# A change to a kernel

A Trainium2 kernel in raw Bass. Each change is traced through the code before it is run; then its result is given, and at the end why.

## The inputs

The reference program's inputs, by name, type and shape:

~~~text
L0_attn_x: float32 [2, 2048, 256]
L0_attn_qkv_w: float32 [256, 768]
L0_attn_qkv_b: float32 [768]
L0_attn_out_w: float32 [256, 256]
L0_attn_out_b: float32 [256]
L0_ffn_g1: float32 [256]
L0_ffn_be1: float32 [256]
L0_ffn_mix_w: float32 [256, 256]
L0_ffn_mix_b: float32 [256]
L0_ffn_g2: float32 [256]
L0_ffn_be2: float32 [256]
L0_ffn_router_w: float32 [256, 8]
L0_ffn_w1: float32 [8, 256, 1024]
L0_ffn_b1: float32 [8, 1024]
L0_ffn_w2: float32 [8, 1024, 256]
L0_ffn_b2: float32 [8, 256]
~~~

## The kernel

This version passes the check below. Parts that the changes do not touch are left out, as marked.

~~~python
import concourse.bass as bass
from concourse import mybir
from contextlib import ExitStack
F32 = mybir.dt.float32
BF16 = mybir.dt.bfloat16
I32 = mybir.dt.int32
U32 = mybir.dt.uint32
ALU = mybir.AluOpType
ACT = mybir.ActivationFunctionType
AX = mybir.AxisListType
B, S, D = 2, 2048, 256
H, HD = 16, 16
E, F = 8, 1024
P = 128
BH = B * H
T = B * S
NT = T // P
KT = S // P
QC = S // 512
KC = D // P
GT = 4
GROUPS = NT // GT
PARTS = 3
Q_ORDER = (0, 0, 0, 1, 1, 2)
K_ORDER = (0, 1, 2, 0, 1, 0)
# ... lines 26 to 29 left out
QUAD = 4
UNITS = H // QUAD
# ... lines 32 to 35 left out
EARLY_GROUPS = GROUPS - 2
# ... lines 37 to 40 left out
    def sb(self, name, shape, dtype):
        return self.stack.enter_context(self.nc.sbuf_tensor(name, shape, dtype))
# ... lines 43 to 47 left out
    def __init__(self, engine, sem, base=0):
        self.engine, self.sem, self.base, self.n = engine, sem, base, 0
# ... lines 50 to 53 left out
def project(nc, dram, keep, hi_all):
    with ExitStack() as stack:
# ... lines 56 to 58 left out
        room = keep["w1_place"]
# ... lines 60 to 68 left out
        XT = 4
        xT = room[:, 0:XT * KC * 512].rearrange("p (u k n) -> p u k n", u=XT, k=KC)
        x_in = room[:, 2 * slot_words:2 * slot_words + 2 * GT * D].rearrange("p (u a n) -> p u a n", u=2, a=GT)
        lower_at = 2 * slot_words + 2 * GT * D
        lower_words = 4 * (PARTS - 1) * 256
        lower = [place.bitcast(BF16).rearrange("p (k t n) -> p k t n", k=4, t=PARTS - 1) for place in (
            room[:, lower_at:lower_at + lower_words], m.sb("qk_lower_odd", [P, lower_words], F32)[:, :])]
        rest = room[:, 3 * slot_words:3 * slot_words + 4 * 512].rearrange("p (k n) -> p k n", k=4)
        squares_at = 3 * slot_words + 4 * 512
        squares = room[:, squares_at:squares_at + 2 * 4 * 256].bitcast(BF16).rearrange("p (u k n) -> p u k n", u=2, k=4)
        select = m.sb("select", [P, KC, 4, 32], BF16)
        key_sum = m.sb("key_sum", [P, KC, GROUPS], F32)
        mean = m.sb("bd_mean", [P, B, KC], F32)
        key_mean = m.sb("bd_key_mean", [P, B, KC, 32], BF16)
        longest_in = m.sb("bd_longest_in", [P, GROUPS], F32)
# ... lines 84 to 99 left out
        loaded_w = m.sem("pj_loaded_w")
# ... lines 101 to 114 left out
        x_turned = m.sem("pj_x_turned")
        xT_ready = [m.sem(f"pj_xT_ready{i}") for i in range(KC)]
# ... lines 117 to 139 left out
        identity, v_all = keep["identity"], keep["v_all"]
        V_EARLY = QC
        def tokens(g):
            return slice(g * 512, (g + 1) * 512)
        with nc.Block() as block:
            @block.sync
            def _(sp):
                def load_x(g):
                    if g >= 2:
                        sp.wait_ge(x_turned, KC * (g - 1))
                    sp.dma_start(x_in[:, g % 2, :, :], x_rows[tokens(g), :].rearrange("(a p) n -> p a n", p=P)
                                 ).then_inc(loaded_x[g % 2], 16)
                def store_parts(g):
                    b, c = g // QC, g % QC
# ... lines 154 to 161 left out
                def store_negmid(b):
                    sp.wait_ge(negmid_ready, b + 1)
                    for c in range(QC):
# ... lines 165 to 168 left out
                sp.dma_start(raw[:, 0:KC, :], dram["qkv_w"].rearrange("(s p) n -> p s n", p=P)).then_inc(loaded_w, 16)
                load_x(0)
                sp.dma_start(raw[:, KC, :], dram["qkv_b"].partition_broadcast(P)).then_inc(loaded_b, 16)
                load_x(1)
# ... lines 173 to 177 left out
                for g in range(GROUPS):
                    if g + 2 < GROUPS:
                        load_x(g + 2)
                    if g:
                        store_parts(g - 1)
                    if g == QC + 1:
                        for ft in range(2, 4):
                            for u in range(2):
                                sp.wait_ge(stored[u][ft], 32 * (QC // 2))
                    if g > QC:
                        first = 2 * (g - QC - 1)
                        load_k(sp, dram, keep, 0, 0, range(first, first + 2))
                    if g == GROUPS - 1:
# ... lines 191 to 193 left out
                        sp.wait_ge(k_squared, 2 * QC)
                        sp.wait_ge(stored_mid, 16 * (1 + QC))
                        load_q_rows(sp, dram, keep, 0, 0, 0)
                store_parts(GROUPS - 1)
                store_negmid(1)
                for ft in range(4):
                    for u in range(2):
                        sp.wait_ge(stored[u][ft], 32 * (GROUPS // 2))
                sp.wait_ge(stored_mid, 16 * (1 + B * QC))
            @block.gpsimd
            def _(pool):
                g_ = nc.gpsimd
                for tile in (keep["identity"], keep["identity16"]):
                    g_.memset(tile[:, :], 0.0).then_inc(filled, 1)
                pool.wait_ge(filled, 2)
                for tile in (keep["identity"], keep["identity16"]):
# ... lines 210 to 222 left out
                for g in range(GROUPS):
# ... lines 224 to 239 left out
            def _(act):
# ... lines 241 to 244 left out
                def copy_xT(g, kc):
                    act.wait_ge(x_turned, KC * g + kc + 1)
                    nc.scalar.activation(xT[:, g % XT, kc, :], p_x[kc][:, :], ACT.Identity).then_inc(xT_ready[kc], 1)
# ... lines 248 to 267 left out
                for g in range(2):
                    for kc in range(KC):
                        copy_xT(g, kc)
                act.wait_ge(bias_ready, 1)
                for g in range(GROUPS):
                    if g == QC + 2:
# ... lines 274 to 284 left out
                    if g + 2 < GROUPS:
                        copy_xT(g + 2, 0)
                root(1)
            @block.vector
            def _(dve):
# ... lines 290 to 298 left out
                dve.wait_ge(loaded_w, 16)
# ... lines 300 to 328 left out
                def add_v(g, i):
                    b, c = g // QC, g % QC
# ... lines 331 to 336 left out
                def read_norms(g):
                    b, c = g // QC, g % QC
# ... lines 339 to 342 left out
                def find_longest(b):
                    dve.wait_ge(norms_read, 2 * QC * (b + 1))
                    v.tensor_reduce(longest[:, b:b + 1], longest_in[:, b * QC:(b + 1) * QC], AX.X, ALU.max
                                    ).then_inc(longest_ready, 1)
                    bounding.then(v.tensor_reduce(mean[:, b, :], key_sum[:, :, b * QC:(b + 1) * QC], AX.X, ALU.add))
# ... lines 348 to 363 left out
                for g in range(GROUPS):
# ... lines 365 to 368 left out
                    if g == QC + 1:
# ... lines 370 to 372 left out
                    if g == QC + 2:
                        set_middle(0)
                    if g + 2 < GROUPS:
                        dve.wait_ge(x_turned, KC * (g + 2) + 2)
                        v.tensor_copy(xT[:, (g + 2) % XT, 1, :], p_x[1][:, :]).then_inc(xT_ready[1], 1)
# ... lines 378 to 382 left out
                read_norms(GROUPS - 1)
# ... lines 384 to 399 left out
            def _(pe):
                def turn_x(g):
                    pe.wait_ge(loaded_x[g % 2], 16 * (g // 2) + 16)
                    for kc in range(KC):
                        if g:
                            pe.wait_ge(xT_ready[kc], g)
                        if g >= 3:
                            pe.wait_ge(norms_read, 2 * (g - 2))
                        for a in range(GT):
                            last = nc.tensor.transpose(p_x[kc][:, a * P:(a + 1) * P],
                                                       x_in[:, g % 2, a, kc * P:(kc + 1) * P], identity[:, :])
                        last.then_inc(x_turned, 1)
                def take_v(g):
                    for kc in range(KC):
                        pe.wait_ge(xT_ready[kc], g + 1)
                    for i in range(2):
                        if g:
                            pe.wait_ge(v_ready, 2 * (g - 1) + i + 1)
                        for a in range(2):
                            tok = (2 * i + a) * P
                            for kc in range(KC):
                                last = nc.tensor.matmul(p_v[i][:, a, :], xT[:, g % XT, kc, tok:tok + P],
                                                        w_v[:, kc, :], start=(kc == 0), stop=(kc == KC - 1))
                        last.then_inc(v_done, 1)
                def take_qk(g, ft):
                    if g:
                        pe.wait_ge(rest_ready, 4 * (g - 1) + ft + 1)
                    for kc in range(KC):
                        pe.wait_ge(xT_ready[kc], g + 1)
                    for kc in range(KC):
                        last = nc.tensor.matmul(p_qk[ft][:, :], w_qk[:, kc, ft, :], xT[:, g % XT, kc, :],
                                                start=(kc == 0), stop=(kc == KC - 1))
                    last.then_inc(qk_done, 1)
                def take_norms(g):
                    turns = min(g + 3, GROUPS)
                    for kc in range(KC):
                        pe.wait_ge(xT_ready[kc], turns)
# ... lines 437 to 446 left out
                def average(b):
# ... lines 448 to 450 left out
                    else:
                        pe.wait_ge(rest_ready, 4 * GROUPS)
                    for kc in range(KC):
                        for c in range(QC):
                            last = nc.tensor.matmul(p_mean[b][32 * c:32 * c + 32, :], key_mean[:, b, kc, :],
                                                    hi_all[:, kc, tokens(b * QC + c)],
# ... lines 457 to 459 left out
                turn_x(0)
                turn_x(1)
# ... lines 462 to 464 left out
                for ft in range(4):
                    last = nc.tensor.transpose(p_qk[0][:, ft * P:(ft + 1) * P], w_qk[:, KC, ft, :], identity[:, :])
                last.then_inc(bias_turned, 1)
                pe.wait_ge(filled, 7)
                for g in range(GROUPS):
# ... lines 470 to 477 left out
                    if g + 2 < GROUPS:
                        turn_x(g + 2)
                    if g == QC + 1:
# ... lines 481 to 485 left out
                take_norms(GROUPS - 1)
# ... lines 487 to 490 left out
                nc.tensor.transpose(p_qk[2][:, 0:P], b_in[:, :], identity[:, :]).then_inc(b1_turned, 1)
# ... lines 492 to 497 left out
def load_head(engine, dram, bh, q_rows, k_rows, loaded):
    for n, (part_q, part_k) in enumerate(zip(Q_ORDER, K_ORDER)):
# ... lines 500 to 502 left out
def maxima(nc, dram, keep):
    with ExitStack() as stack:
# ... lines 505 to 515 left out
        scored = m.sem("mx_scored")
# ... lines 517 to 523 left out
        with nc.Block() as block:
            @block.sync
            def _(sp):
                wide = sp.value_load(keep["wide"][0:1, 0:1], min_val=0, max_val=P)
                with sp.If(wide > 0):
                    sp.sem_inc(stored, 16)
                    sp.sem_inc(parts_turned, 1)
# ... lines 531 to 541 left out
            def _(pe):
                wide = pe.value_load(keep["wide"][0:1, 0:1], min_val=0, max_val=P)
                with pe.If(wide > 0):
                    with pe.Fori(0, BH) as bh:
                        pe.wait_ge(loaded, (bh + 1) * (16 * 12))
                        for qt in range(KT):
                            if qt >= 2:
                                pe.wait_ge(reduced, bh * KT + qt - 1)
                            for c in range(QC):
# ... lines 551 to 553 left out
                            last.then_inc(scored, 1)
# ... lines 555 to 559 left out
            def _(dve):
                wide = dve.value_load(keep["wide"][0:1, 0:1], min_val=0, max_val=P)
                with dve.If(wide > 0):
                    nc.vector.memset(columns[:, :], 0.0)
                    with dve.Fori(0, BH) as bh:
                        steps = Chain(dve, split, bh * 4)
                        for qt in range(KT):
                            dve.wait_ge(scored, bh * KT + qt + 1)
# ... lines 568 to 597 left out
        last = dve.bn_stats(w["stats"][:, a, :], inp[:, a, :])
# ... lines 599 to 614 left out
        last = dve.tensor_scalar(out[:, a, :], inp[:, a, :], w["rstd"][:, a:a + 1], w["shift"][:, a:a + 1],
                                 ALU.mult, ALU.add)
# ... lines 617 to 623 left out
def load_k(sp, dram, keep, b, q, pieces=range(len(K_ORDER))):
    for n in pieces:
        src = dram["qk"][1][K_ORDER[n], (b * H + q * QUAD) * HD:(b * H + (q + 1) * QUAD) * HD, :]
        sp.dma_start(keep["k_rows"][n * HD:(n + 1) * HD, quad(q), :],
                     src.rearrange("(h w) n -> w h n", w=HD)).then_inc(keep["loaded_k"][q], 16)
# ... lines 629 to 637 left out
def attend_route_experts(nc, dram, keep):
    PAIR = 2
    BUFFERS = 3
    NG = KT * QUAD // PAIR
    RING = 6
    NB = UNITS * NG
    NR = UNITS * KT
    LEAD = 2 * KT
    FIRST = (2, 0, 1)
# ... lines 647 to 653 left out
    assert NB % RING == 2 and NB % BUFFERS == 2
    with ExitStack() as stack:
# ... lines 656 to 667 left out
        small = m.ps("at_small", [P, 512])
# ... lines 669 to 688 left out
        both = m.sb("rt_both", [P, GT, E], BF16)
# ... lines 690 to 694 left out
        iota_e = m.sb("rt_iota_e", [P, E], F32)
        lower = m.sb("rt_lower", [P, P], BF16)
        ones = m.sb("rt_ones", [P, P], BF16)
        zero_rows = m.sb("rt_zero_rows", [P, D], F32)
        pad_home = m.sb("rt_pad_home", [P, E, 2], I32)
        spare = m.sb("rt_spare", [P, 1], F32)
        spare_y = m.sb("ex_spare_y", [P, 1], F32)
        spare_a = m.sb("at_spare_a", [P, 1], F32)
        spare_v = m.sb("rt_spare_v", [P, 1], F32)
        carry = m.sb("rt_carry", [P, E], F32)
        scratch = {"iota_e": iota_e, "iota_t": m.sb("rt_iota_t", [P, EARLY], F32),
                   "tiles_i": m.sb("rt_tiles_i", [P, E], I32), "row": m.sb("rt_row", [P, EARLY], F32),
                   "passed": m.sb("rt_passed", [P, EARLY, E], F32)}
        scratch.update({n: m.sb("rt_" + n, [P, E], F32) for n in ("count", "tiles", "cum", "cum2", "used")})
        FC = F // P
        W1_RING = 3
        XR = SLOT_TILES
        room = keep["place"]
        at_quad, at_v, at_probs = 2 * S, 2 * S * UNITS, 2 * S * UNITS + probs_at
        w1_at = [at_v + BH * KT * HD // 2, at_v + BH * KT * HD // 2 + KC * F, 0]
        w1_now = [room[:, a:a + KC * F].rearrange("p (s n) -> p s n", s=KC) for a in w1_at]
# ... lines 716 to 730 stand in the diff
        v_copied = m.sem("at_v_copied")
        scored = m.sem("at_scored")
        exp_done = m.sem("at_exp_done")
        weighed = m.sem("at_weighed")
        o_copied = m.sem("at_o_copied")
        den_ready = m.sem("at_den_ready")
        o_normed = m.sem("at_o_normed")
        repacked = [m.sem(f"at_repacked{u}") for u in range(2)]
        small_done = m.sem("at_small_done")
        small_read = m.sem("at_small_read")
        loaded_w = m.sem("rt_loaded_w")
        loaded_x = m.sem("rt_loaded_x")
        constants_ready = m.sem("rt_constants_ready")
        carry_ready = m.sem("rt_carry_ready")
        step = m.sem("rt_step")
        x_biased = m.sem("rt_x_biased")
        norm1_ready = m.sem("rt_norm1_ready")
        total_ready = m.sem("rt_total_ready")
        x2_ready = m.sem("rt_x2_ready")
        kept = m.sem("rt_kept")
        kept_stored = m.sem("rt_kept_stored")
# ... lines 752 to 764 left out
        final = room[:, at_quad:at_quad + NT * D].rearrange("p (a n) -> p a n", a=NT)
# ... lines 766 to 778 left out
        loaded_rows = [m.sem(f"ex_loaded_rows{r}") for r in range(XR)]
        loaded_b2 = m.sem("ex_loaded_b2")
        x_turned = m.sem("ex_x_turned")
        xT_ready = m.sem("ex_xT_ready")
        hidden = m.sem("ex_hidden")
        h_ready = m.sem("ex_h_ready")
# ... lines 785 to 790 left out
        identity = keep["identity"]
        STEPS = 3 * LN_STEPS + 19
        LAST = GROUPS - 1
# ... lines 794 to 799 left out
        def slot(n):
            return n % RING if n < NB - 2 else n % RING + 2
        def held_before(n):
            earlier = [m for m in range(n) if slot(m) == slot(n)]
            return earlier[-1] if earlier else max(m for m in range(NB) if slot(m) == slot(n)) - NB
        def rounds_reading(n):
            before = 0 if n >= 0 else NR
            n = n % NB
            return (n // NG) * KT + n % NG // PAIR + 1 - before
# ... lines 809 to 816 left out
        def first_job(i):
            return (i - 1) * JOBS
        with nc.Block() as block:
            @block.sync
            def _(sp):
                def load_q(b, c, q, unit):
                    sp.wait_ge(scored, unit * NG + NG)
                    load_q_rows(sp, dram, keep, b, c, q)
                def repack(unit):
                    if isinstance(unit, int) and unit < 0:
                        return
                    i, q = unit // UNITS, unit % UNITS
                    sp.wait_ge(o_normed, unit + 1)
                    if i:
                        sp.wait_ge(small_done, (i - 1) * JOBS + 2)
                    for h in range(QUAD):
                        row = (q % 2) * QUAD * HD + h * HD
                        sp.dma_start(heads_T[row:row + HD, q // 2, :], o_sb[q % 2][2 * HD * h:2 * HD * h + HD, :]
                                     ).then_inc(repacked[q % 2], 16)
                def load_x(i):
                    sp.wait_ge(x_biased, i + 1)
                    sp.dma_start(x_in[:, :, :], x_rows[bass.ds(i * 512, 512), :].rearrange("(a p) n -> p a n", p=P)
                                 ).then_inc(loaded_x, 16)
                def keep_sum(i):
                    sp.wait_ge(kept, i + 2)
                    sp.dma_start(dram["rows_out"][bass.ds(i * 512, 512), :].rearrange("(a p) n -> p a n", p=P),
                                 total[:, :, :]).then_inc(kept_stored, 16)
                sp.sem_inc(scored, 2 * NG)
                def load_first_k(q):
                    load_k(sp, dram, keep, 0, q)
                    sp.dma_start(k_rows[ROWS:ROWS_M, quad(q), :], k_rows[ROWS:ROWS_M, quad(0), :]
                                 ).then_inc(loaded_k[q], 16)
                load_first_k(1)
                load_q(0, 0, 1, 1)
                sp.wait_ge(scored, 2 * NG + NG // 2)
                load_first_k(2)
                load_q(0, 0, 2, 2)
                repack(0)
                load_first_k(3)
                load_q(0, 0, 3, 3)
                for dst, src in ((out_w, "out_w"), (mix_w, "mix_w"), (router_w, "router_w")):
                    sp.dma_start(dst[:, :, :], dram[src].rearrange("(s p) n -> p s n", p=P)).then_inc(loaded_w, 16)
                repack(1)
                for k, name in enumerate(rows):
# ... lines 861 to 879 stand in the diff
                    sp.dma_start(w2[:, e, :, :], dram["w2"][e].rearrange("(s p) n -> p s n", p=P)
                                 ).then_inc(loaded_w2, 16)
                def load_rows(i, r):
                    row = sp.value_load(keep["tile_row"][0:1, bass.ds(i, 1)], min_val=0, max_val=E * REGION - P)
                    if not (isinstance(i, int) and i < XR):
                        sp.wait_ge(added, i * 16 - XR * 16 + 16)
                    sp.dma_start(rows_now[:, r, :], dram["rows_in"][bass.ds(row, P), :]).then_inc(loaded_rows[r], 16)
                def load_w1(i, u):
                    e = sp.value_load(keep["tile_expert"][0:1, bass.ds(i, 1)], min_val=0, max_val=E - 1)
                    src = dram["w1"][bass.ds(e, 1), :, :].rearrange("o (s p) n -> p (o s) n", p=P)
                    if not (isinstance(i, int) and i < W1_RING):
                        sp.wait_ge(hidden, i * 2 - W1_RING * 2 + 2)
                    sp.dma_start(w1_now[u][:, :, :], src).then_inc(loaded_w1[u], 16)
                sp.wait_ge(v_copied, QC * UNITS)
                load_w2(E - 2)
                load_w2(E - 1)
                for c in range(1, QC - 1):
                    for q in range(UNITS):
                        load_q(1, c, q, (c + QC) * UNITS + q)
                        repack((c + QC) * UNITS + q - 2)
                    load_x(c + QC)
                    keep_sum(c + QC - 1)
                for q in range(UNITS):
                    load_q(1, QC - 1, q, LAST * UNITS + q)
                    repack(LAST * UNITS + q - 2)
                load_x(LAST)
                load_w2(0)
                load_w2(1)
                sp.wait_ge(scored, 2 * NG + LAST * NB + 2 * NG)
                load_w2(2)
                load_w2(3)
                keep_sum(LAST - 1)
                sp.wait_ge(planned, 1)
                sp.wait_ge(v_copied, GROUPS * UNITS)
                load_w1(0, 0)
                load_w1(1, 1)
                sp.wait_ge(scored, 2 * NG + LAST * NB + 3 * NG)
                load_w2(4)
                load_w2(5)
                repack(GROUPS * UNITS - 2)
# ... lines 920 to 923 left out
                sp.wait_ge(scored, 2 * NG + LAST * NB + NB)
                load_w1(2, 2)
                sp.wait_ge(weighed, GROUPS * NR + LEAD)
                sp.dma_start(b2[:, :, :], dram["b2"].partition_broadcast(P)).then_inc(loaded_b2, 16)
                repack(GROUPS * UNITS - 1)
# ... lines 929 to 936 left out
                keep_sum(LAST)
# ... lines 938 to 950 left out
                sp.wait_ge(sent, GROUPS + 1)
# ... lines 952 to 968 left out
            def _(pool):
# ... lines 970 to 1006 left out
                def end_sending(i):
                    pool.wait_ge(scattered, (i + 1) * (16 * 2 * GT))
                    pool.sem_inc(sent, 1)
                g = nc.gpsimd
                g.memset(ones[:, :], 1.0).then_inc(constants_ready, 1)
                pool.wait_ge(constants_ready, 1)
                g.affine_select(out=lower[:, :], in_=ones[:, :], compare_op=ALU.is_gt, fill=0.0, base=0,
                                pattern=[[1, P]], channel_multiplier=-1).then_inc(constants_ready, 1)
                g.iota(iota_e[:, :], pattern=[[1, E]], base=0, channel_multiplier=0,
                       allow_small_or_imprecise_dtypes=True).then_inc(constants_ready, 1)
                g.iota(scratch["iota_t"][:, :], pattern=[[1, EARLY]], base=0, channel_multiplier=0,
                       allow_small_or_imprecise_dtypes=True).then_inc(constants_ready, 1)
                g.iota(home[:, :, :], pattern=[[0, 2], [P, GT]], base=0, channel_multiplier=1
                       ).then_inc(constants_ready, 1)
                g.iota(pad_home[:, :, :], pattern=[[P, E], [0, 2]], base=2 * T, channel_multiplier=1
                       ).then_inc(constants_ready, 1)
                g.memset(zero_rows[:, :], 0.0).then_inc(constants_ready, 1)
                pool.wait_ge(constants_ready, 7)
                g.memset(pad_home[:, :, 1:2], 0).then_inc(constants_ready, 1)
                pool.wait_ge(v_ones, 2)
                pool.sem_inc(weighed, LEAD)
# ... lines 1028 to 1030 left out
                copy_v(UNITS, (1 // QC, 0))
                pool.wait_ge(loaded_w, 16 * 9)
                pool.sem_inc(kept, 1)
                pool.sem_inc(sent, 1)
                pool.sem_inc(x_biased, 1)
                pool.sem_inc(kept_stored, 16)
                add_bias(0)
                for i in range(1, GROUPS):
                    for q in range(UNITS):
                        if i < LAST or q + 1 < UNITS:
                            copy_v(i * UNITS + q + 1, ((i + (q + 1) // UNITS) // QC, (q + 1) % UNITS))
# ... lines 1042 to 1048 left out
                def finish(i, r):
                    u = r % 2
                    e = pool.value_load(keep["tile_expert"][0:1, bass.ds(i, 1)], min_val=0, max_val=E - 1)
                    pool.wait_ge(x_turned, i + 1)
                    nc.gpsimd.tensor_tensor(biased[:, :], b2[:, bass.ds(e, 1), :].rearrange("p o n -> p (o n)"),
                                            rows_now[:, r, D + 1:D + 2].broadcast_to([P, D]), ALU.mult
# ... lines 1055 to 1059 left out
                    if not (isinstance(i, int) and i == 0):
                        pool.wait_ge(added, i * 16)
                    nc.gpsimd.tensor_tensor(spare_y[:, :], zero_rows[:, 0:1], zero_rows[:, 1:2], ALU.add)
                    nc.gpsimd.indirect_dma_start(
                        out=dram["rows_out"], in_=y[:, u, :], in_offset=None,
                        out_offset=bass.IndirectOffsetOnAxis(ap=rows_now[:, r, D:D + 1].bitcast(U32), axis=0),
# ... lines 1066 to 1082 left out
                pool.wait_ge(kept_stored, 16 * (GROUPS + 1))
# ... lines 1084 to 1090 left out
            def _(act):
                def exponentials(i, routed):
                    for n in range(NB):
                        act.wait_ge(scored, i * NB + scored_before(n) + 2 * NG)
# ... lines 1095 to 1102 left out
                def silu(i, r):
# ... lines 1104 to 1106 left out
                    for fc in range(FC):
                        if fc % (FC // 2) == 0:
                            act.wait_ge(hidden, i * 2 + 1 + fc // (FC // 2))
                        last = nc.scalar.activation(hT[:, u, fc, :], p_h[u][:, fc, :], ACT.Silu,
                                                    bias=keep["b1"][:, bass.ds(e, 1), fc])
                        if fc % (FC // 2) == FC // 2 - 1:
                            last.then_inc(h_ready, 1)
                def copy_xT(i, r):
                    act.wait_ge(x_turned, i + 1)
                    nc.scalar.activation(xT[:, r % 2, :, :], p_x[:, :, :], ACT.Identity).then_inc(xT_ready, 1)
                def scale_y(i, r):
                    u = r % 2
                    act.wait_ge(y_done, i + 3)
                    if not (isinstance(i, int) and i < 2):
                        act.wait_ge(added, i * 16 - 16)
                    nc.scalar.activation(y[:, u, :], p_y[u][:, :], ACT.Identity, scale=rows_now[:, r, D + 1:D + 2]
                                         ).then_inc(y_scaled, 1)
                def tile(turn, r, left):
                    i = turn * XR + r
                    if left > 1:
                        silu(i + 1, (r + 1) % XR)
                    if left > 3:
                        copy_xT(i + 3, (r + 3) % XR)
                    scale_y(i, r)
                nc.scalar.activation(spare_a[:, :], identity[:, 0:1], ACT.Exp)
# ... lines 1132 to 1142 stand in the diff
                    for r in range(XR):
                        tile(turn, r, TILES)
                        if turn * XR + r == ROUTER_AFTER:
                            router(LAST)
                with act.Fori(TAIL_TURNS, EARLY_TURNS - 1) as turn:
                    for r in range(XR):
                        tile(turn, r, TILES)
                act.wait_ge(planned, 2)
                with act.Fori(EARLY_TURNS - 1, TURNS - 1) as turn:
                    for r in range(XR):
                        tile(turn, r, TILES)
                for i in range((TURNS - 1) * XR, TILES):
                    tile(TURNS - 1, i % XR, TILES - i)
                act.wait_ge(step_final, LN_SCALE_STEPS)
                for a in range(BY_ACT * GT):
                    last = nc.scalar.activation(final[:, a, :], final[:, a, :], ACT.Identity,
                                                bias=w_final["shift"][:, a:a + 1], scale=w_final["rstd"][:, a:a + 1])
                    if a % GT == GT - 1:
                        last.then_inc(normed_act, 1)
            @block.tensor
            def _(pe):
                def score(i, n):
                    q, g = n // NG, n % NG
                    if g == 0 or n == 2:
                        pe.wait_ge(loaded_k[q], (i // QC) * (16 * 6) + 16 * (6 if q == 0 else 7))
                        pe.wait_ge(loaded_q[q % 2], i * (2 * 16 * 7) + (q // 2 + 1) * (16 * 7))
                    for s in range(PAIR):
                        kt, h = (g * PAIR + s) // QUAD, (g * PAIR + s) % QUAD
                        for j in range(0, P, 32):
                            last = nc.tensor.matmul(p_s[n % BUFFERS][j:j + 32, s * 512:(s + 1) * 512],
                                                    k_rows[0:ROWS_M, quad(q).start + h, kt * P + j:kt * P + j + 32],
                                                    q_rows[q % 2][0:ROWS_M, h, :], start=True, stop=True)
                    last.then_inc(scored, 1)
                def weigh(i, q, kt):
                    if kt == 0:
                        pe.wait_ge(v_copied, i * UNITS + q + 1)
                        pe.wait_ge(o_copied, i * UNITS + q + 1)
                    for h in range(QUAD):
                        g, s = (kt * QUAD + h) // PAIR, (kt * QUAD + h) % PAIR
                        last = nc.tensor.matmul(p_o[32 * h:32 * h + 32, :], v_one[q % 2][:, h, kt, :],
                                                probs[:, slot(q * NG + g), s * 512:(s + 1) * 512],
                                                start=(kt == 0), stop=(kt == KT - 1))
                    last.then_inc(weighed, 1)
                def turn(src, kc, job):
                    pe.wait_ge(small_read, job + 1)
                    for a in range(GT):
                        last = nc.tensor.transpose(small[:, a * P:(a + 1) * P], src[:, a, kc * P:(kc + 1) * P],
                                                   keep["identity"][:, :])
# ... lines 1191 to 1196 left out
                def product(weights, moved, tiles, width, job, pieces):
                    for piece in pieces:
                        n, kc = piece // KC, piece % KC
                        a = tiles[n]
                        if piece == 0:
                            pe.wait_ge(small_read, job + 1)
                        last = quarters(small[:, n * width:(n + 1) * width], moved[:, kc, a * P:(a + 1) * P],
# ... lines 1204 to 1208 left out
                def count(i, job):
                    pe.wait_ge(both_ready, i + 1)
                    pe.wait_ge(small_read, job + 1)
                    quarters(small[:, 0:GT * E], lower, both[:, :, :], True, True)
                    quarters(small[:, GT * E:2 * GT * E], ones, both[:, :, :], True, True, lone=True
                             ).then_inc(small_done, 1)
                def route(i, at, job):
                    if at in OUT_AT:
# ... lines 1217 to 1220 left out
                        return product(out_w, heads_T, (2 * half, 2 * half + 1), D, job, (first, first + 1))
                    elif at in NORM_AT:
                        pe.wait_ge(norm1_ready, i + 1)
                        turn(norm1, NORM_AT[at], job)
                    elif at in MIX_AT:
                        half, first = MIX_AT[at]
                        return product(mix_w, turned, (2 * half, 2 * half + 1), D, job, (first, first + 1))
                    elif at in SENT_AT:
                        pe.wait_ge(norm2_ready, i + 1)
                        turn(sent_rows[:, 0, :, 0:D], SENT_AT[at], job)
                    elif at in ROUTER_AT:
                        first = ROUTER_AT[at]
                        return product(router_w, turned, range(GT), E, job, range(first, first + 4))
                    elif at == COUNT_AT:
                        count(i, job)
                    else:
                        return 0
                    return 1
                def attend(i, routed, is_last, job):
                    for n in range(NB):
                        pe.wait_ge(exp_done, i * NB + n + 1)
                        if n + BUFFERS < NB:
                            score(i, n + BUFFERS)
                        elif not is_last:
                            score(i + 1, FIRST[n + BUFFERS - NB])
                        q, g = n // NG, n % NG
                        for kt in rounds_at(g):
# ... lines 1248 to 1267 stand in the diff
                def hide(turn, r, i):
                    u, slot = r % 2, r % W1_RING
                    pe.wait_ge(xT_ready, i + 1)
                    pe.wait_ge(loaded_w1[slot], turn * (16 * (XR // W1_RING)) + 16 * (r // W1_RING) + 16)
                    pe.wait_ge(h_ready, i * 2 + 2)
                    for fc in range(FC):
                        for kc in range(KC):
                            last = nc.tensor.matmul(p_h[u][:, fc, :], w1_now[slot][:, kc, fc * P:(fc + 1) * P],
                                                    xT[:, u, kc, :], start=(kc == 0), stop=(kc == KC - 1))
                        if fc % (FC // 2) == FC // 2 - 1:
                            last.then_inc(hidden, 1)
                def reduce(r, i):
                    u = r % 2
                    e = pe.value_load(keep["tile_expert"][0:1, bass.ds(i, 1)], min_val=0, max_val=E - 1)
                    pe.wait_ge(y_scaled, i + 1)
                    for fc in range(FC):
                        if fc % (FC // 2) == 0:
                            pe.wait_ge(h_ready, i * 2 + 5 + fc // (FC // 2))
                        last = nc.tensor.matmul(p_y[u][:, :], hT[:, u, fc, :],
                                                w2[:, bass.ds(e, 1), fc, :].rearrange("p o n -> p (o n)"),
                                                start=(fc == 0), stop=(fc == FC - 1))
                    last.then_inc(y_done, 1)
                def tile(turn, r, left, between=None):
# ... lines 1291 to 1296 stand in the diff
                        turn_x(turn + (r + 3) // XR, (r + 3) % XR, i + 3)
# ... lines 1298 to 1303 stand in the diff
                    for at in TAIL_AT.get(point, ()):
# ... lines 1305 to 1316 stand in the diff
                        tile(lap, r, TILES, route_last)
                with pe.Fori(TAIL_TURNS, EARLY_TURNS) as lap:
                    for r in range(XR):
                        tile(lap, r, TILES)
                pe.wait_ge(planned, 2)
                with pe.Fori(EARLY_TURNS, TURNS - 1) as lap:
                    for r in range(XR):
                        tile(lap, r, TILES)
                for i in range((TURNS - 1) * XR, TILES):
                    tile(TURNS - 1, i % XR, TILES - i)
            @block.vector
            def _(dve):
                v = nc.vector
                class Job:
                    def __init__(self, first):
                        self.first, self.n = first, 0
                    def arrived(self):
                        dve.wait_ge(small_done, self.first + self.n + 1)
                        self.n += 1
                def copy_out(i, q):
                    unit = i * UNITS + q
                    dve.wait_ge(weighed, unit * KT + KT + LEAD)
                    if unit >= 2:
                        dve.wait_ge(repacked[q % 2], unit // 2 * (16 * QUAD))
                    v.tensor_copy(o_sb[q % 2][:, :], p_o[:, :]).then_inc(o_copied, 1)
                    dve.wait_ge(o_copied, unit + 2)
# ... lines 1343 to 1349 left out
                def route(i, steps, job, beside):
                    def turned_half(kc):
                        job.arrived()
                        v.tensor_copy(turned[:, kc, :], small[:, :]).then_inc(small_read, 1)
                    def add_total(out, half):
                        job.arrived()
                        tiles = slice(2 * half, 2 * half + 2)
                        v.tensor_tensor(out[:, tiles, :], small[:, :].rearrange("p (a n) -> p a n", a=2),
                                        total[:, tiles, :], ALU.add).then_inc(small_read, 1)
# ... lines 1359 to 1362 left out
                    dve.wait_ge(small_read, job.first + job.n + 1)
# ... lines 1364 to 1381 left out
                    dve.wait_ge(small_read, job.first + job.n + 1)
                    dve.sem_inc(x2_ready, 1)
# ... lines 1384 to 1397 left out
                    job.arrived()
                    logits = small[:, 0:GT * E].rearrange("p (a e) -> p a e", a=GT)
# ... lines 1400 to 1402 left out
                    dve.sem_inc(shifted, 1)
                    dve.sem_inc(small_read, 1)
# ... lines 1405 to 1431 left out
                    job.arrived()
                    counts = small[:, 0:2 * GT * E].rearrange("p (n a e) -> p n a e", n=2, a=GT)
# ... lines 1434 to 1436 left out
                    dve.sem_inc(small_read, 1)
# ... lines 1438 to 1442 left out
                    v.tensor_copy(pos[:, :, :], pos_f[:, :, :]).then_inc(placed, 1)
                for u in range(2):
                    v.memset(v_one[u][:, :, :, HD:], 1.0).then_inc(v_ones, 1)
                dve.wait_ge(constants_ready, 8)
                v.tensor_scalar(carry[:, :], iota_e[:, :], float(REGION), None, ALU.mult).then_inc(carry_ready, 1)
                dve.wait_ge(carry_ready, 1)
                dve.sem_inc(doubled, 1)
                for q in range(UNITS - 1):
                    copy_out(0, q)
                dve.wait_ge(loaded_w, 16 * 9)
                for i in range(1, LAST):
                    job = Job(first_job(i))
                    steps = Chain(dve, step, (i - 1) * STEPS)
                    copy_out(i - 1, UNITS - 1)
                    route(i - 1, steps, job, True)
                    assert job.n == JOBS and steps.n == STEPS, (job.n, steps.n)
                job = Job(first_job(LAST))
                steps = Chain(dve, step, (LAST - 1) * STEPS)
                copy_out(LAST - 1, UNITS - 1)
                making = Chain(dve, made)
                plan_early(nc, dve, making, carry, keep, scratch, planned)
# ... lines 1464 to 1469 stand in the diff
                final_steps = Chain(dve, step_final)
                for g in range(PIECES):
                    dve.wait_ge(loaded_sum[g], 16)
                    last = norm_stats(v, final, w_final, range(g * GT, (g + 1) * GT))
                final_steps.then(last)
                norm_factors(v, final_steps, w_final)
                assert final_steps.n == LN_SCALE_STEPS, final_steps.n
                for a in range(BY_ACT * GT, NT):
                    last = v.tensor_scalar(final[:, a, :], final[:, a, :], w_final["rstd"][:, a:a + 1],
                                           w_final["shift"][:, a:a + 1], ALU.mult, ALU.add)
                    if a % GT == GT - 1:
                        last.then_inc(normed_dve, 1)
def count_tiles(v, steps, carry, scratch, up):
    iota_e = scratch["iota_e"]
    count, tiles_i, tiles = scratch["count"], scratch["tiles_i"], scratch["tiles"]
    steps.then(v.scalar_tensor_tensor(count[:, :], iota_e[:, :], -float(REGION), carry[:, :], ALU.mult, ALU.add))
    steps.then(v.tensor_scalar(tiles_i[:, :], count[:, :], float(up), None, ALU.add))
    steps.then(v.tensor_scalar(tiles_i[:, :], tiles_i[:, :], 7, None, ALU.logical_shift_right))
    steps.then(v.tensor_copy(tiles[:, :], tiles_i[:, :]))
def running_sum(v, steps, scratch):
    tiles, cum, cum2 = scratch["tiles"], scratch["cum"], scratch["cum2"]
# ... lines 1491 to 1538 left out
def program(nc, dram):
    with ExitStack() as stack:
        m = Mem(nc, stack)
        keep = {
            "identity": m.sb("identity", [P, P], F32),
# ... lines 1544 to 1573 left out
def kernel(**inputs):
# ... lines 1575 to 1579 left out
    arrays, dram = {}, {}
# ... lines 1581 to 1583 left out
    for name, a in arrays.items():
        dram[name[3:]] = nc.dram_tensor(name, a.shape, _mybir.dt.from_np(a.dtype), kind="ExternalInput").ap()
    dram["out"] = nc.dram_tensor("out_0", (B, S, D), F32, kind="ExternalOutput").ap()
    dram["qk"] = [nc.dram_tensor(f"{n}_parts", (PARTS, BH * HD, S), BF16, kind="Internal").ap() for n in "qk"]
    dram["negmax"] = nc.dram_tensor("negmax", (BH, PARTS, S), BF16, kind="Internal").ap()
    dram["rows_in"] = nc.dram_tensor("rows_in", (E * REGION, ROW), F32, kind="Internal").ap()
    dram["rows_out"] = nc.dram_tensor("rows_out", (2 * T + E * P, D), F32, kind="Internal").ap()
    dram["kept"] = nc.dram_tensor("kept", (T, D), F32, kind="Internal").ap()
# ... lines 1592 to 1594 left out
~~~

## The check

Each version is built for the chip and then run in the instruction-level simulator with its race detector on. The run must end, and the outputs must be finite and agree with the reference within bounds. A version can fail by a data race, a semaphore race, a deadlock, NaN or inf, wrong values, a read of memory that it has not written, or a refusal by the build. The simulator fills memory that was never written with NaN and refuses most reads of bytes that still belong to an earlier tile.

## Change 1, to the kernel above

~~~diff
--- before.py
+++ after.py
@@ -716,15 +716,15 @@
         hT = room[:, KC * F:2 * KC * F].rearrange("p (u s n) -> p u s n", u=2, s=FC)
         w2 = room[:, at_quad:at_quad + E * FC * D].rearrange("p (e s n) -> p e s n", e=E, s=FC)
         b2 = room[:, at_probs:at_probs + E * D].rearrange("p (e n) -> p e n", e=E)
-        xT_at = at_probs + E * D
-        xT = room[:, xT_at:xT_at + 2 * KC * P].rearrange("p (u s n) -> p u s n", u=2, s=KC)
-        y_at = xT_at + 2 * KC * P
+        xT = m.sb("ex_xT", [P, 2, KC, P], F32)
+        y_at = at_probs + E * D
         y = room[:, y_at:y_at + 2 * D].rearrange("p (u n) -> p u n", u=2)
         biased = room[:, y_at + 2 * D:y_at + 3 * D]
         rows_now = v_one[0][:, :, :, :].rearrange("p h a w -> p (h a w)")[:, 0:XR * ROW].rearrange("p (r n) -> p r n", r=XR)
         p_h = [p_s[u][:, 0:FC * P].rearrange("p (s n) -> p s n", s=FC) for u in range(2)]
         p_y = [p_s[2][:, u * 512:u * 512 + D] for u in range(2)]
         p_x = p_o[:, 0:KC * P].rearrange("p (s n) -> p s n", s=KC)
+        p_x_first = small[:, :].rearrange("p (t s n) -> p t s n", t=2, s=KC)
         loaded_q = keep["loaded_q"]
         loaded_k = keep["loaded_k"]
         v_ones = m.sem("at_v_ones")
@@ -861,19 +861,29 @@
                     sp.wait_ge(scored, 2 * NG + 2 * NG + (k + 3) * (NG // 8))
                     sp.dma_start(rows[name][:, :], dram[name].partition_broadcast(P)).then_inc(loaded_w, 16)
                 load_x(0)
-                for c in range(1, QC):
+                def load_second_k(q):
+                    for n in range(len(K_ORDER)):
+                        sp.wait_ge(scored, 2 * NG + (QC - 1) * NB + (q + 1) * NG + NG // 4 + n * (NG // 8))
+                        load_k(sp, dram, keep, 1, q, (n,))
+                for c in range(1, QC - 1):
                     for q in range(UNITS):
                         load_q(0, c, q, c * UNITS + q)
                         repack(c * UNITS + q - 2)
                     load_x(c)
                     keep_sum(c - 1)
                 for q in range(UNITS):
-                    sp.wait_ge(scored, 2 * NG + (QC - 1) * NB + (q + 1) * NG)
+                    load_q(0, QC - 1, q, (QC - 1) * UNITS + q)
+                    repack((QC - 1) * UNITS + q - 2)
+                    if q == UNITS - 2:
+                        load_second_k(0)
+                load_x(QC - 1)
+                keep_sum(QC - 2)
+                load_second_k(1)
+                for q in range(UNITS):
                     load_q(1, 0, q, QC * UNITS + q)
-                    for n in range(len(K_ORDER)):
-                        sp.wait_ge(scored, 2 * NG + (QC - 1) * NB + (q + 1) * NG + n * (NG // 8))
-                        load_k(sp, dram, keep, 1, q, (n,))
                     repack(QC * UNITS + q - 2)
+                    if q < 2:
+                        load_second_k(q + 2)
                 load_x(QC)
                 keep_sum(QC - 1)
                 def load_w2(e):
@@ -1132,11 +1142,8 @@
                 exponentials(0, False)
                 for i in range(1, GROUPS):
                     exponentials(i, True)
-                act.sem_inc(h_ready, 4)
                 act.sem_inc(y_scaled, 2)
                 act.wait_ge(planned, 1)
-                copy_xT(0, 0)
-                copy_xT(1, 1)
                 silu(0, 0)
                 copy_xT(2, 2)
                 for turn in range(TAIL_TURNS):
@@ -1248,20 +1255,22 @@
                             weigh(i, q, kt)
                         if routed:
                             job = job + route(i - 1, n, job)
+                        if is_last and n == NB - 4:
+                            pe.wait_ge(small_read, job + 1)
+                            turn_first(0)
+                            turn_first(1)
+                        if is_last and n == NB - 2:
+                            hide(0, 0, 0)
                     return job
-                pe.sem_inc(o_copied, 1)
-                pe.sem_inc(small_read, 1)
-                for n in FIRST:
-                    score(0, n)
-                attend(0, False, False, 0)
-                pe.wait_ge(loaded_w, 16 * 9)
-                pe.wait_ge(constants_ready, 8)
-                for i in range(1, GROUPS - 1):
-                    attend(i, True, False, first_job(i))
+                def turn_first(r):
+                    pe.wait_ge(loaded_rows[r], 16)
+                    for kc in range(KC):
+                        last = nc.tensor.transpose(p_x_first[:, r, kc, :], rows_now[:, r, kc * P:(kc + 1) * P],
+                                                   identity[:, :])
+                    last.then_inc(x_turned, 1)
                 def turn_x(turn, r, i):
                     pe.wait_ge(loaded_rows[r], turn * 16 + 16)
-                    if not (isinstance(i, int) and i == 0):
-                        pe.wait_ge(xT_ready, i)
+                    pe.wait_ge(xT_ready, i)
                     for kc in range(KC):
                         last = nc.tensor.transpose(p_x[:, kc, :], rows_now[:, r, kc * P:(kc + 1) * P], identity[:, :])
                     last.then_inc(x_turned, 1)
@@ -1291,6 +1300,9 @@
                     i = turn * XR + r
                     if left > 1:
                         hide(turn + (r + 1) // XR, (r + 1) % XR, i + 1)
+                    if isinstance(i, int) and i == 0:
+                        pe.wait_ge(o_copied, GROUPS * UNITS + 1)
+                        turn_x(0, 2, 2)
                     if between:
                         between(2 * i + 1)
                     if left > 3:
@@ -1298,6 +1310,16 @@
                     reduce(r, i)
                     if between:
                         between(2 * i + 2)
+                pe.sem_inc(o_copied, 1)
+                pe.sem_inc(small_read, 1)
+                pe.sem_inc(h_ready, 4)
+                for n in FIRST:
+                    score(0, n)
+                attend(0, False, False, 0)
+                pe.wait_ge(loaded_w, 16 * 9)
+                pe.wait_ge(constants_ready, 8)
+                for i in range(1, GROUPS - 1):
+                    attend(i, True, False, first_job(i))
                 job = attend(LAST, True, True, first_job(LAST))
                 routed_job = [job]
                 def route_last(point):
@@ -1305,12 +1327,6 @@
                         routed_job[0] += route(LAST, at, routed_job[0])
                 pe.wait_ge(planned, 1)
                 pe.sem_inc(y_done, 2)
-                pe.wait_ge(o_copied, GROUPS * UNITS + 1)
-                turn_x(0, 0, 0)
-                turn_x(0, 1, 1)
-                hide(0, 0, 0)
-                route_last(0)
-                turn_x(0, 2, 2)
                 pe.wait_ge(loaded_w2, 16 * E)
                 for lap in range(TAIL_TURNS):
                     for r in range(XR):
@@ -1464,6 +1480,8 @@
                 route(LAST - 1, steps, job, True)
                 job = Job(first_job(GROUPS))
                 steps = Chain(dve, step, LAST * STEPS)
+                dve.wait_ge(x_turned, 2)
+                v.tensor_copy(xT[:, :, :, :], p_x_first[:, :, :, :]).then_inc(xT_ready, 2)
                 copy_out(LAST, UNITS - 1)
                 route(LAST, steps, job, False)
                 plan_rest(nc, dve, making, carry, keep, scratch, ended, planned)
~~~

### Trace

1. The diff, hunk by hunk.
 - Buffers: `xT` leaves `room` for a new SBUF tensor `ex_xT`, `y`/`biased` move down to `at_probs + E * D`, and `p_x_first` views PSUM `small`.
 - SP: the batch-1 key loads become `load_second_k`, with later `scored` thresholds and new places.
 - ACT: the `h_ready` increment and `copy_xT(0, 0)`, `copy_xT(1, 1)` go.
 - PE `attend`: at n = NB-4, `turn_first` of two tiles into `small`; at NB-2, `hide(0, 0, 0)`. `turn_x` loses its i == 0 case.
 - PE `tile`: for i == 0, a wait on `o_copied` and `turn_x(0, 2, 2)`.
 - PE start moves below the definitions and gains `sem_inc(h_ready, 4)`.
 - PE tail: the old first turns, `hide(0, 0, 0)` and `route_last(0)` go.
 - DVE: `wait_ge(x_turned, 2)` and one copy `p_x_first` -> `xT`, `xT_ready` +2.

2. Sizes. KT = 16, NG = 32, NB = 128, UNITS = 4, NR = 64. `ex_xT` is 2*2*128*4 = 2048 bytes per partition, a small growth; the total cannot be formed. `p_x_first` is 2*2*128 = 512 fp32, exactly the 2 KiB bank of `small`. The DVE copy has one PSUM input and fp32 output in SBUF, which is legal.

3. Second-batch keys. Counts are taken relative to 2*NG + 3*NB = 448, the start of group 3. Quad q is last read at count 32(q+1). `load_second_k(0)` waits 40, 44, ..., 60; quad 0 finished at 32. FIRST = (2, 0, 1) permutes only the first three, so count 32 still covers n = 0..31. Quad 1 waits 72..92 (free at 64), quad 2 104..124 (free at 96), quad 3 136..156 (free at 128). No piece overwrites keys still read.

4. Could those waits starve PE? `load_q(0, 3, 3, 15)` waits absolute 512, relative 64, after key 0's 60. `load_q(1, 0, 0, 16)` waits relative 96, after key 1's 92. Unit 17 waits 128, after key 2's 124; unit 18 waits 160, after key 3's 156. `score(4, 32)` needs key 1 near relative 160, `score(4, 64)` key 2 near 192 and `score(4, 96)` key 3 near 224. All thresholds precede their need. `load_x(3)` and `keep_sum(2)` still stand between the unit 15 and unit 16 queries. Six increments of 16 per quad keep `(i // QC) * (16 * 6) + 16 * (6 if q == 0 else 7)` right. No cycle.

5. `turn_first` at n = 124 of group 7. Does `small` still hold an unread job? `pe.wait_ge(small_read, job + 1)` follows `job = job + route(...)`, so every job issued so far has been read. Whether any route position is 125..127 depends on the left-out tables; none is shown.

6. `rows_now` aliases `v_one[0]`, used by even quads. Unit 31 uses `v_one[1]`. `pe.wait_ge(loaded_rows[r], 16)` orders the data read. Can that DMA be issued while PE stands at n = 124? `load_rows(0, ..)` is in left-out lines, either 920 to 923, just after `repack(GROUPS * UNITS - 2)`, or after the `weighed` wait. The first spot needs only unit 30, whose weighing precedes n = 124, and even the following `scored` wait for NB is met, since `score(7, 127)` is issued earlier in n = 124. The second spot would hang. The printed lines do not decide it, but `repack(30)` is exactly the point where `v_one[0]` becomes free.

7. `hide(0, 0, 0)` at n = 126. It writes `p_h[0]` = `p_s[0]`; 126 % 3 = 0, and PE has passed `wait_ge(exp_done, 7*128 + 127)`, so ACT finished reading score 126. Score 127 sits in `p_s[1]`. `loaded_w1[0]` is filled by `load_w1(0, 0)`, needing `planned` 1 and `v_copied` 32, both reachable. `h_ready >= 2` is met by PE's own earlier +4. `xT_ready >= 1` comes from DVE after `route(LAST - 1, ...)`, which needs jobs up to 124 and copies up to unit 30, not weighing of unit 31. No visible cycle.

8. Counting shared semaphores. `h_ready`: PE +4 at the start, ACT +1 only after `hidden`, so order is fixed. `xT_ready`: DVE +2, then ACT's `copy_xT(2, 2)` after `x_turned >= 3`; PE's third turn waits `xT_ready >= 2`. `x_turned`: 1, 2 from `turn_first`, then 3, all PE. No wait can be met by a rival increment.

9. Does a route job overwrite `small` before DVE's copy has read it? The next job's `small_read` threshold does not cover that copy. However, `tile(0, 0)` first runs `hide(0, 1, 1)`, whose `pe.wait_ge(xT_ready, i + 1)` is 2. This is the copy's completion, and `between(1)` comes after. `xT[:, 0]` is rewritten by `copy_xT(2, 2)` only after `x_turned` 3, behind `hide(0, 0, 0)` and `hide(0, 1, 1)` on PE; the Trainium skill (TensorE: Matmul & The Clock Gate) states matmuls complete in program order.

10. `turn_x(0, 2, 2)` writes `p_x` in `p_o`. `pe.wait_ge(o_copied, GROUPS * UNITS + 1)` = 33 requires DVE's final `copy_out`. DVE does the xT copy first, then `copy_out(LAST, 3)`, which waits for all weighing; PE has issued it all by then. Closed.

11. Early effects of x_turned. Pool's `finish(0, 0)` waits only `x_turned >= 1` in the printed lines and writes `biased`, inside the probs region. PE may still be weighing. But the same instruction reads `b2`, whose DMA follows `wait_ge(weighed, GROUPS * NR + LEAD)`. `x_turned` never implied that DMA's completion, so a `loaded_b2` wait must stand before it in the left-out lines, and it implies all weighing. `y` is written after `y_done` 3, behind every weigh. `hT` at words 2048..4095 covers quad 3's keys, read up to score 127; `silu(0, 0)` writes it only after `hidden`, which `hide(0, 0, 0)` raises behind that score on PE.

12. The removed `route_last(0)`: jobs at point 0 of `TAIL_AT` would vanish and DVE would stall. That table is left out. A job there would need `repack(31)`, several transfers after the last weigh, so an empty point 0 is plausible. It stays open.

13. PE transposes in `small`: each covers distinct 128-column blocks. The Trainium skill (PSUM) says `first_mm` clears bits, not data, so the four results coexist.

14. Weighing. The riskiest new access is the reuse of `small` for two turned tiles. It is closed by `pe.wait_ge(small_read, job + 1)` before it and `pe.wait_ge(xT_ready, i + 1)` in `hide(0, 1, 1)` after it. A hang through the hidden row loads, job positions or point 0 remains possible; nothing printed establishes one. The forecast is a pass.

Verdict before the run: it passes the check (chance of passing: 75 in 100).

### Result

The version passed the check. It also gave the right result on a Trainium2 chip.

## Why change 1 passed

A near version failed with a data race:

~~~text
PsumBankConflict: PSUM bank conflict (core 0): DVE READ(at_small) and the earlier PE WRITE(at_small) both use PSUM bank 7, partitions 0-31, and nothing orders them: the earlier instruction is PE instruction #11322 and engine DVE is only synchronized with PE instructions through #11320.
Prior Instruction I-23641 :  PE Matmult out=[dt.float32@at_small_set+384:[[512, 128], [1, 128]]] in=[dt.float32@identity_set:[[128, 128], [1, 128]], dt.float32@at_v0_set+386:[[2048, 128], [1, 128]]] start_tensor_calc=True stop_tensor_calc=True is_transpose=True tile_size=(128, 128) tile_position=(0, 0)  update:S[ex_x_turned]++1
[cut]
~~~

From that version to this one:

~~~diff
--- before.py
+++ after.py
@@ -1481,7 +1481,6 @@
                 job = Job(first_job(GROUPS))
                 steps = Chain(dve, step, LAST * STEPS)
-                for t in range(2):
-                    dve.wait_ge(x_turned, t + 1)
-                    v.tensor_copy(xT[:, t, :, :], p_x_first[:, t, :, :]).then_inc(xT_ready, 1)
+                dve.wait_ge(x_turned, 2)
+                v.tensor_copy(xT[:, :, :, :], p_x_first[:, :, :, :]).then_inc(xT_ready, 2)
                 copy_out(LAST, UNITS - 1)
                 route(LAST, steps, job, False)
~~~

The place most easily broken is `small`. Both `turn_first` tiles fill the one 512-word fp32 bank that DVE then reads. `dve.wait_ge(x_turned, 2)` keeps the whole read behind all four transposes.

The near version waited `t + 1` and copied `p_x_first[:, t, :, :]`. With `x_turned` at 1, DVE could read words 0 to 255 while PE wrote tile 1 into words 256 to 511. The message names the last such write: offset 384 = 256 + 128, so r = 1, kc = 1, with `update:S[ex_x_turned]++1`. It is #11322. DVE was ordered only through #11320, two instructions back, which equals KC = 2 and so is likely tile 0's last transpose.

Disjoint columns give no protection. The message objects to the shared bank 7, partitions 0-31. The Trainium skill (PSUM) states the same rule: two engines on one bank and quadrant at once collide, at any address. The near version was not run on the chip here.

On the other side, the transposes follow `pe.wait_ge(small_read, job + 1)`, and `route_last` jobs in the tail follow `hide(0, 1, 1)`, which needs `xT_ready` at 2, reached only when the copy completes.

The trace in hindsight. Steps 5 and 9 carried the pass: `small` is free before the turns and not reused by the tail before the copy completes. The sharpest risk was missed. No step tests DVE's read against PE's second tile in the same bank; step 8 only counts `x_turned`, and step 13 considers only written bits between transposes. `dve.wait_ge(x_turned, 2)` appears only in step 1, without the bank rule, and step 14 omits it.

Step 5 (route positions 125 to 127), step 6 (where the row loads stand), step 11 (a `loaded_b2` wait) and step 12 (point 0 of `TAIL_AT`) rested on left-out lines. The pass rules out a hang from steps 6 and 12 and a reported race from 11, without showing those lines.

To carry over. When several PE writes fill one PSUM bank for a Vector read, check that the read waits for the last write into that bank and quadrant, not only for the write of the columns it reads.
